# A change to a kernel

A Trainium2 kernel in Tile for eight cores. Each change is traced through the code before it is run; then its result is given, and at the end why.

## The inputs

From the reference program:

~~~python
kernel_name = 'mk_sandwich_d1_jaxref_r4_2019e7'
~~~

The reference program's inputs, by name, type and shape, before any split over the cores:

~~~text
L0_attn_x: bfloat16 [4, 1024, 512]
L0_attn_w_qkv: bfloat16 [1536, 512]
L0_attn_b_qkv: bfloat16 [1536]
L0_attn_w_out: bfloat16 [512, 512]
L0_attn_b_out: bfloat16 [512]
L0_ffn_router_weight: bfloat16 [8, 512]
L0_ffn_gate_up_proj: bfloat16 [8, 704, 512]
L0_ffn_down_proj: bfloat16 [8, 512, 352]
L0_ffn_sh_gate_w: bfloat16 [1408, 512]
L0_ffn_sh_up_w: bfloat16 [1408, 512]
L0_ffn_sh_down_w: bfloat16 [512, 1408]
L0_ffn_shared_gate_w: bfloat16 [1, 512]
~~~

## The kernel

This version passes the check below.

~~~python
import math
import ml_dtypes
import numpy as np
from concourse import bass, mybir
from concourse.libnrt import PhysicalAddress, get_dma_mask_from_physical, logical_to_physical_core_id
ALL = ("core_a", "core_b", "hbm")
BF = mybir.dt.bfloat16
HF = mybir.dt.float16
F32 = mybir.dt.float32
U32 = mybir.dt.uint32
I32 = mybir.dt.int32
ACT = mybir.ActivationFunctionType
ALU = mybir.AluOpType
AX = mybir.AxisListType
RG = [list(range(8))]
EPS = 1e-5
NT = 15
ROW = 514
FAR = 1 << 20
def input_shard_spec():
    return {
        "L0_attn_x": (("core_a", "core_b"), "hbm", None),
        "L0_ffn_gate_up_proj": (ALL, None, None),
        "L0_ffn_down_proj": (ALL, None, None),
        "L0_ffn_sh_gate_w": (ALL, None),
        "L0_ffn_sh_up_w": (ALL, None),
        "L0_ffn_sh_down_w": (ALL, None),
    }
def _consts():
    n_h = 16
    start = 2.0 ** (-(2.0 ** (-(math.log2(n_h) - 3))))
    slope = np.array([start ** (i + 1) for i in range(n_h)], dtype=np.float64)
    lam = np.exp(-slope)
    pos = np.arange(128, dtype=np.float64)
    diff = pos[None, :] - pos[:, None]
    mask = np.zeros((128, 4, 4, 128))
    qdec = np.zeros((128, 4, 128))
    lamn = np.zeros((128, 4, 4, 32))
    kdec = np.zeros((128, 16))
    for g in range(4):
        for j in range(4):
            h = 4 * g + j
            mask[:, j, g, :] = np.where(diff >= 0, lam[h] ** np.maximum(diff, 0), 0.0)
            qdec[32 * j : 32 * j + 32, g, :] = lam[h] ** (pos + 1.0)
            kdec[:, h] = lam[h] ** (127.0 - pos)
            for n in range(4):
                lamn[32 * j : 32 * j + 32, n, g, :] = lam[h] ** (128.0 * n)
    hf = np.float16
    ident_h = np.eye(128).astype(hf)
    upper = (pos[:, None] < pos[None, :]).astype(hf)
    ones_h = np.ones((128, 128), hf)
    hfc = np.concatenate(
        [ident_h, qdec.reshape(128, 512).astype(hf), upper, ones_h, mask.reshape(128, 2048).astype(hf)], axis=1
    )
    bfc = np.eye(128).astype(ml_dtypes.bfloat16)
    odd = np.zeros((128, 8))
    odd[:, 1::2] = 1.0
    iota8 = np.tile(np.arange(8.0), (128, 1))
    e = np.arange(8)
    tri = np.tile(((e[None, :] < e[:, None]) * 128.0).reshape(1, 64), (128, 1))
    thr = np.tile(np.arange(4) * 128.0, (128, 1))
    jv = np.tile(np.arange(16.0) * 128.0, (128, 1))
    fc = np.concatenate([lamn.reshape(128, 512), kdec, odd, iota8, tri, thr, jv], axis=1).astype(np.float32)
    pair = (np.arange(2)[None, :, None] * 512 + np.arange(4)[None, None, :] * 128 + np.arange(128)[:, None, None])
    pair = pair.reshape(128, 8).astype(np.uint32)
    init = np.zeros((128, ROW // 2), np.uint32)
    init[:, ROW // 2 - 1] = FAR
    return hfc, bfc, fc, pair, init
def kernel(tc, ins, outs):
    nc = tc.nc
    PE = mybir.EngineType.PE
    out = outs[0]
    x = ins["L0_attn_x"]
    hfc_np, bfc_np, fc_np, pair_np, init_np = _consts()
    hfc_d = nc.inline_tensor(hfc_np, name="hfc")
    bfc_d = nc.inline_tensor(bfc_np, name="bfc")
    fc_d = nc.inline_tensor(fc_np, name="fc")
    pair_d = nc.inline_tensor(pair_np, name="pairc")
    init_d = nc.inline_tensor(init_np, name="initc")
    hS = nc.dram_tensor("hS", [NT * 128, ROW], HF)
    yD = nc.dram_tensor("yD", [1024, 512], BF)
    with (
        tc.sbuf_pool(name="per", bufs=1) as per,
        tc.sbuf_pool(name="wk", bufs=2) as wk,
        tc.psum_pool(name="ps", bufs=4) as ps,
    ):
        att_cm = tc.sbuf_pool(name="att", bufs=1)
        att = att_cm.__enter__()
        pid = nc.vector.partition_id()
        def psum(shape, dt, name):
            return ps.tile(shape, dt, tag="ps", name=name)
        def psum2(shape, dt, name):
            return ps.tile(shape, dt, tag="sc", name=name)
        order = tc.manual_schedule()
        order.__enter__()
        xs = per.tile([128, 4, 512], BF, name="xs")
        xv = x[:, :, :].rearrange("a (t p) h -> p (a t) h", p=128)
        nc.sync.dma_start(out=xs[:, 0:1], in_=xv[:, 0:1])
        nc.scalar.dma_start(out=xs[:, 1:2], in_=xv[:, 1:2])
        nc.sync.dma_start(out=xs[:, 2:4], in_=xv[:, 2:4])
        hfc = per.tile([128, 2944], HF, name="hfc_s")
        nc.sync.dma_start(out=hfc[:, 0:128], in_=hfc_d[:, 0:128])
        b12 = att.tile([12, 128], BF, name="b12")
        nc.scalar.dma_start(out=b12[:], in_=ins["L0_attn_b_qkv"][:].rearrange("(a b) -> a b", a=12))
        bfc = per.tile([128, 128], BF, name="bfc_s")
        nc.scalar.dma_start(out=bfc[:], in_=bfc_d[:, :])
        wqkv = per.tile([128, 4, 1536], BF, tag="wqkv", name="wqkv")
        for part in (1, 2, 0):
            sl = slice(part * 512, part * 512 + 512)
            nc.sync.dma_start_transpose(out=wqkv[:, :, sl], in_=ins["L0_attn_w_qkv"][sl, :])
        vbias = att.tile([128, 512], BF, name="vbias")
        nc.sync.dma_start(out=vbias[:], in_=ins["L0_attn_b_qkv"][1024:1536].unsqueeze(0).broadcast_to([128, 512]))
        fc = per.tile([128, 512 + 16 + 8 + 8 + 64 + 4 + 16], F32, name="fc_s")
        nc.sync.dma_start(out=fc[:], in_=fc_d[:, :])
        m_gu = att.tile([128, 4, 2, 176], BF, name="m_gu")
        nc.sync.dma_start_transpose(out=m_gu[:, :, 0, :], in_=ins["L0_ffn_sh_gate_w"][:, :])
        nc.sync.dma_start_transpose(out=m_gu[:, :, 1, :], in_=ins["L0_ffn_sh_up_w"][:, :])
        m_egu = att.tile([128, 4, 704], BF, name="m_egu")
        nc.sync.dma_start_transpose(out=m_egu[:], in_=ins["L0_ffn_gate_up_proj"][0, :, :])
        nc.sync.dma_start(out=hfc[:, 896:2944], in_=hfc_d[:, 896:2944])
        m_sd = per.tile([128, 11, 64], BF, name="m_sd")
        nc.sync.dma_start_transpose(out=m_sd[:], in_=ins["L0_ffn_sh_down_w"][:, :])
        wout = att.tile([128, 4, 512], BF, name="wout")
        nc.sync.dma_start_transpose(out=wout[:], in_=ins["L0_attn_w_out"][:, :])
        nc.sync.dma_start(out=hfc[:, 128:896], in_=hfc_d[:, 128:896])
        ednat = att.tile([128, 4, 352], BF, name="ednat")
        nc.sync.dma_start(
            out=ednat[:], in_=ins["L0_ffn_down_proj"][0, :, :].rearrange("(a p) i -> p a i", p=128)
        )
        rwn = att.tile([9, 512], BF, name="rwn")
        nc.sync.dma_start(out=rwn[0:8, :], in_=ins["L0_ffn_router_weight"][:, :])
        nc.sync.dma_start(out=rwn[8:9, :], in_=ins["L0_ffn_shared_gate_w"][:, :])
        obias = att.tile([1, 512], BF, name="obias")
        nc.sync.dma_start(out=obias[:], in_=ins["L0_attn_b_out"][:].rearrange("(a b) -> a b", a=1))
        pairt = per.tile([128, 8], U32, name="pairt")
        nc.sync.dma_start(out=pairt[:], in_=pair_d[:, :])
        initt = att.tile([128, ROW // 2], U32, name="initt")
        nc.sync.dma_start(out=initt[:], in_=init_d[:, :])
        nc.sync.dma_start(
            out=hS[:, :].rearrange("(j p) r -> p j r", p=128),
            in_=initt[:].bitcast(HF).unsqueeze(1).broadcast_to([128, NT, ROW]),
        )
        ident = hfc[:, 0:128]
        qdec = hfc[:, 128:640].rearrange("p (g c) -> p g c", g=4)
        upper = hfc[:, 640:768]
        ones_h = hfc[:, 768:896]
        mask = hfc[:, 896:2944].rearrange("p (a b) -> p a b", a=4)
        lamn = fc[:, 0:512]
        kdec = fc[:, 512:528]
        oddt = fc[:, 528:536]
        iota8 = fc[:, 536:544]
        tri = fc[:, 544:608].rearrange("p (a b) -> p a b", a=8)
        thr = fc[:, 608:612]
        jv = fc[:, 612:628]
        neghalf = per.tile([128, 4], F32, name="neghalf")
        nc.gpsimd.memset(neghalf[:], -0.5)
        ones = per.tile([1, 128], BF, name="ones")
        nc.gpsimd.memset(ones[:], 1.0)
        bd = att.tile([128, 4, 4, 128], HF, name="bd")
        nc.gpsimd.memset(bd[:], 0.0)
        sloc = att.tile([128, 5, 128], F32, name="sloc")
        nc.gpsimd.memset(sloc[:, 0, :], 0.0)
        nc.scalar.activation(sloc[:, 4, 0:1], sloc[:, 0, 0:1], ACT.Silu)
        warm = psum([128, 512], F32, "warm")
        for _ in range(10):
            nc.tensor.matmul(warm[:], bd[:, 0, 0, :], bd[:, 0].rearrange("p g f -> p (g f)"), start=True, stop=True)
        a_gu = per.tile([128, 8, 8, 176], BF, name="a_gu")
        a_egu = per.tile([128, 8, 4, 704], BF, name="a_egu")
        a_ed = per.tile([128, 8, 3, 512], BF, name="a_ed")
        a_st = per.tile([128, 8, 128], HF, name="a_st")
        m_ed = att.tile([128, 3, 512], BF, name="m_ed")
        m_st = per.tile([128, 128], HF, name="m_st")
        def rstd_of(var, rstd, k):
            ve = wk.tile([128, k], F32, tag=f"ve{k}", name="ve")
            nc.vector.tensor_scalar_add(ve[:], var, EPS)
            nc.gpsimd.tensor_tensor(out=rstd, in0=ve[:], in1=neghalf[:, 0:k], op=ALU.pow)
        def stats(src, mv):
            st = wk.tile([128, 6], F32, tag="st", name="st", bufs=4)
            nc.vector.bn_stats(out=st[:], in_=src)
            nc.vector.bn_aggr(out=mv, in_=st[:])
        u = per.tile([128, 4, 512], HF, name="u")
        sh2 = per.tile([128, 4], F32, name="sh2")
        hT = per.tile([128, 4, 512], HF, name="hT")
        rw_s = per.tile([128, 4, 16], BF, name="rw_s")
        sig = per.tile([128, 4], F32, name="sig")
        w12 = per.tile([128, 2, 4], F32, name="w12")
        posu = per.tile([128, 2, 4], U32, name="posu")
        ej = per.tile([1, 16], I32, name="ej")
        if True:
            zk = att.tile([128, 2 * 4 * ROW], HF, tag="zk", name="zk")
            zT = zk[:, 0:2048].rearrange("p (a b) -> p a b", a=4)
            kd = zk[:, 2048:4096].rearrange("p (a b) -> p a b", a=4)
            mv1 = att.tile([128, 4, 2], F32, name="mv1")
            rs1 = att.tile([128, 4], F32, name="rs1")
            zs = []
            def znorm(t):
                z = wk.tile([128, 512], HF, tag="z", name="z", bufs=4)
                nc.vector.tensor_scalar(
                    out=z[:], in0=xs[:, t, :], scalar1=mv1[:, t, 0:1], scalar2=rs1[:, t : t + 1],
                    op0=ALU.subtract, op1=ALU.mult,
                )
                zs.append(z)
            stats(xs[:, 0, :], mv1[:, 0, :])
            stats(xs[:, 1, :], mv1[:, 1, :])
            rstd_of(mv1[:, 0:2, 1], rs1[:, 0:2], 2)
            stats(xs[:, 2, :], mv1[:, 2, :])
            stats(xs[:, 3, :], mv1[:, 3, :])
            rstd_of(mv1[:, 2:4, 1], rs1[:, 2:4], 2)
            for t in range(4):
                znorm(t)
            cc_cm = tc.collective(
                replica_groups=RG,
                shared_outs=[a_gu[:], a_egu[:], a_ed[:], a_st[:], m_gu[:], m_egu[:], m_sd[:]],
                sems=4,
            )
            cc = cc_cm.__enter__()
            sems = cc.sems
            def bcast(k, dst, src, pattern, cc=cc, sems=sems):
                inc = cc.remote_dma_broadcast_einops(dst, src, remote_sem=sems[k], repeat=pattern)
                cc.wait_inc(sems[k], inc, acquire=[dst])
            bt = psum2([128, 12], BF, "bt")
            nc.tensor.transpose(bt[:], b12[:], bfc[0:12, 0:12])
            bcol = att.tile([128, 12], F32, name="bcol")
            nc.scalar.copy(bcol[:], bt[:])
            for t in range(4):
                tp = psum([128, 4, 128], HF, "tp")
                for hc in range(4):
                    nc.tensor.transpose(tp[:, hc, :], zs[t][:, hc * 128 : hc * 128 + 128], ident)
                if t < 3:
                    nc.scalar.copy(zT[:, :, t * 128 : t * 128 + 128], tp[:])
                else:
                    nc.vector.tensor_copy(zT[:, :, t * 128 : t * 128 + 128], tp[:])
            qT = att.tile([128, 4, 512], HF, name="qT")
            qdT = att.tile([128, 4, 512], HF, name="qdT")
            kT = att.tile([128, 4, 512], HF, name="kT")
            vv = att.tile([128, 4, 512], HF, name="vv")
            for g in range(4):
                pk = psum2([128, 512], F32, "pk")
                for hc in range(4):
                    nc.tensor.matmul(
                        pk[:], wqkv[:, hc, 512 + g * 128 : 640 + g * 128], zT[:, hc, :], start=hc == 0, stop=hc == 3
                    )
                nc.scalar.activation(kT[:, g, :], pk[:], ACT.Identity, bias=bcol[:, 4 + g : 5 + g])
            def vproj(t):
                pv = psum([128, 512], F32, "pv")
                for hc in range(4):
                    nc.tensor.matmul(
                        pv[:], zT[:, hc, t * 128 : t * 128 + 128], wqkv[:, hc, 1024:1536], start=hc == 0, stop=hc == 3
                    )
                nc.vector.tensor_tensor(out=vv[:, t, :], in0=pv[:], in1=vbias[:], op=ALU.add)
            def kdecay(n):
                tk = psum2([128, 16, 32], HF, "tk")
                for g in range(4):
                    nc.tensor.transpose(
                        tk[:, 4 * g : 4 * g + 4, :].rearrange("p a b -> p (a b)"), kT[:, g, n * 128 : n * 128 + 128], ident
                    )
                nc.vector.tensor_tensor(
                    out=kd[:, n, :].rearrange("p (h d) -> p h d", h=16),
                    in0=tk[:],
                    in1=kdec.unsqueeze(2).broadcast_to([128, 16, 32]),
                    op=ALU.mult,
                )
            def qproj(g, half):
                ts = slice(half * 256, half * 256 + 256)
                pq = psum([128, 256], F32, "pq")
                for hc in range(4):
                    nc.tensor.matmul(
                        pq[:], wqkv[:, hc, g * 128 : g * 128 + 128], zT[:, hc, ts], start=hc == 0, stop=hc == 3
                    )
                nc.scalar.activation(qT[:, g, ts], pq[:], ACT.Identity, bias=bcol[:, g : g + 1])
            def qdecay(half):
                ts = slice(half * 256, half * 256 + 256)
                for g in range(4):
                    nc.vector.tensor_tensor(
                        out=qdT[:, g, ts].rearrange("p (n c) -> p n c", n=2),
                        in0=qT[:, g, ts].rearrange("p (n c) -> p n c", n=2),
                        in1=qdec[:, g : g + 1, :].broadcast_to([128, 2, 128]),
                        op=ALU.mult,
                    )
            vproj(0)
            for t in range(1, 4):
                kdecay(t - 1)
                vproj(t)
            kdecay(3)
            qproj(0, 0)
            qproj(1, 0)
            up = psum2([128, 4, 4, 32], F32, "up")
            for n in range(4):
                for h in range(16):
                    hs = slice(h * 32, h * 32 + 32)
                    j = h % 4
                    nc.tensor.matmul(
                        up[32 * j : 32 * j + 32, n, h // 4, :], kd[:, n, hs], vv[:, n, hs], start=True, stop=True
                    )
            qproj(2, 0)
            qproj(3, 0)
            nc.vector.tensor_copy(sloc[:, 1, :], up[:, 0].rearrange("p g d -> p (g d)"))
            for n in range(1, 4):
                tmp = wk.tile([128, 128], F32, tag="stmp", name="stmp")
                nc.vector.tensor_mul(tmp[:], sloc[:, n, :], lamn[:, 128:256])
                nc.vector.tensor_add(sloc[:, n + 1, :], tmp[:], up[:, n].rearrange("p g d -> p (g d)"))
            nc.vector.tensor_copy(m_st[:], sloc[:, 4, :])
            bcast(1, a_st[:], m_st[:], "R p f -> S p R f")
            bcast(0, a_gu[:], m_gu[:].rearrange("p a b k -> p (a b) k"), "R p a k -> S p a R k")
            bcast(2, a_egu[:], m_egu[:], "R p a k -> S p R a k")
            par = att.tile([128, 1], F32, name="par")
            nc.vector.tensor_copy(par[:], oddt[:, bass.ds(pid, 1)])
            lamp = att.tile([128, 512], HF, name="lamp")
            nc.scalar.activation(lamp[:], lamn, ACT.Copy, scale=par[:])
            mvo = att.tile([128, 4, 2], F32, name="mvo")
            r2 = att.tile([128, 4], F32, name="r2")
            mvu = att.tile([128, 4, 2], F32, name="mvu")
            r3 = att.tile([128, 4], F32, name="r3")
            sTms, oaccs, aTs, pos_ = {}, {}, {}, {}
            def scores(n):
                cs = slice(n * 128, n * 128 + 128)
                if n < 2:
                    sTm = sTms[n] = att.tile([128, 4, 512], HF, name=f"sTm{n}")
                else:
                    if n == 2:
                        sTms["late"] = per.tile([128, 2, 4, 512], HF, tag="wqkv", name="sTm_late")
                    sTm = sTms[n] = sTms["late"][:, n - 2]
                sc = [psum2([128, 4, 128], F32, f"sc{j}") for j in range(4)]
                for j in range(4):
                    rw = slice(32 * j, 32 * j + 32)
                    for g in range(4):
                        nc.tensor.matmul(sc[j][:, g, :], kT[rw, g, cs], qT[rw, g, cs], start=True, stop=True)
                for j in range(4):
                    src = sc[j][:].rearrange("p g c -> p (g c)")
                    if True:
                        raw = att.tile([128, 512], HF, tag="raw", name="raw", bufs=2)
                        nc.scalar.copy(raw[:], src)
                        nc.vector.tensor_tensor(out=sTm[:, j, :], in0=raw[:], in1=mask[:, j, :], op=ALU.mult)
            def intra(n):
                oacc = oaccs[n] = psum([128, 4, 128], F32, "oacc")
                for j in (0, 1, 2, 3):
                    for g in range(4):
                        h = 4 * g + j
                        nc.tensor.matmul(
                            oacc[32 * j : 32 * j + 32, g, :],
                            vv[:, n, h * 32 : h * 32 + 32],
                            sTms[n][:, j, g * 128 : g * 128 + 128],
                            start=g == 0, stop=False, skip_group_check=True,
                        )
            def states():
                carry = att.tile([128, 4, 128], HF, name="carry")
                nc.vector.tensor_tensor(
                    out=carry[:], in0=a_st[:, bass.ds(pid & 6, 1), :].broadcast_to([128, 4, 128]),
                    in1=lamp[:].rearrange("p (n f) -> p n f", n=4), op=ALU.mult,
                )
                for j in range(4):
                    rw = slice(32 * j, 32 * j + 32)
                    nc.vector.tensor_tensor(
                        out=bd[rw].rearrange("p n g f -> p (n g) f")[:, :, 32 * j : 32 * j + 32],
                        in0=carry[rw].rearrange("p n (g d) -> p (n g) d", g=4),
                        in1=sloc[rw, 0:4].rearrange("p n (g d) -> p (n g) d", g=4),
                        op=ALU.add,
                    )
            def inter(n):
                cs = slice(n * 128, n * 128 + 128)
                for g in range(4):
                    nc.tensor.matmul(
                        oaccs[n][:, g, :], bd[:, n, g, :], qdT[:, g, cs], start=False, stop=g == 3, skip_group_check=True
                    )
                aT = aTs[n] = att.tile([128, 4, 128], HF, tag="aT", name="aT", bufs=2)
                nc.scalar.copy(aT[:], oaccs[n][:])
            def proj(t):
                po = pos_[t] = psum([128, 512], F32, "po")
                nc.tensor.matmul(po[:], ones[:], obias[:], start=True, stop=False)
                for g in range(4):
                    nc.tensor.matmul(po[:], aTs[t][:, g, :], wout[:, g, :], start=False, stop=g == 3)
                stats(po[:], mvo[:, t, :])
                rstd_of(mvo[:, t, 1:2], r2[:, t : t + 1], 1)
            def resid(t):
                nc.vector.scalar_tensor_tensor(
                    out=u[:, t, :], in0=pos_[t][:], scalar=r2[:, t : t + 1], in1=xs[:, t, :], op0=ALU.mult, op1=ALU.add
                )
                stats(u[:, t, :], mvu[:, t, :])
                rstd_of(mvu[:, t, 1:2], r3[:, t : t + 1], 1)
            nms = {}
            def norm(t):
                nm = wk.tile([128, 1], F32, tag="nm", name="nm")
                nc.vector.scalar_tensor_tensor(
                    out=nm[:], in0=mvu[:, t, 0:1], scalar=-1.0, in1=r3[:, t : t + 1], op0=ALU.mult, op1=ALU.mult
                )
                nc.scalar.activation(
                    hrow[:, 0, t, 0:512], u[:, t, :], ACT.Identity, bias=nm[:], scale=r3[:, t : t + 1]
                )
                nc.vector.scalar_tensor_tensor(
                    out=sh2[:, t : t + 1], in0=mvo[:, t, 0:1], scalar=-1.0, in1=r2[:, t : t + 1],
                    op0=ALU.mult, op1=ALU.mult,
                )
                nc.gpsimd.tensor_copy(hrow[:, 1, t, 0:512], hrow[:, 0, t, 0:512])
            def htrans(t):
                tp2 = psum([128, 4, 128], HF, "tp2")
                for hc in range(4):
                    nc.tensor.transpose(tp2[:, hc, :], hrow[:, 0, t, hc * 128 : hc * 128 + 128], ident)
                nc.scalar.copy(hT[:, :, t * 128 : t * 128 + 128], tp2[:])
            gv = a_gu[:].rearrange("p a r k -> p a (r k)")
            acts = []
            def shared_gu(half, lo, hi):
                if not acts:
                    acts.append(per.tile([128, 11, 512], BF, tag="wqkv", name="act"))
                act = acts[0]
                ts = slice(half * 256, half * 256 + 256)
                for b in range(lo, hi):
                    bs = slice(b * 128, b * 128 + 128)
                    pg = psum2([128, 256], F32, "pg")
                    pu = psum2([128, 256], F32, "pu")
                    for hc in range(4):
                        nc.tensor.matmul(pg[:], gv[:, 2 * hc, bs], hT[:, hc, ts], start=hc == 0, stop=hc == 3)
                    for hc in range(4):
                        nc.tensor.matmul(pu[:], gv[:, 2 * hc + 1, bs], hT[:, hc, ts], start=hc == 0, stop=hc == 3)
                    sg = wk.tile([128, 256], BF, tag="sg", name="sg", bufs=2)
                    nc.scalar.activation(sg[:], pg[:], ACT.Silu)
                    nc.vector.tensor_mul(act[:, b, ts], pu[:], sg[:])
            def own_down():
                for b, lo in enumerate((0, 128, 224)):
                    td = psum([128, 4, 128], BF, "td")
                    for a in range(4):
                        nc.tensor.transpose(td[:, a, :], ednat[:, a, lo : lo + 128], bfc[:])
                    nc.scalar.copy(m_ed[:, b, :], td[:].rearrange("p a b -> p (a b)"))
                nc.gpsimd.memset(m_ed[0:32, 2, :], 0.0)
                rT = psum([128, 4, 16], BF, "rT")
                for hc in range(4):
                    nc.tensor.transpose(rT[:, hc, 0:9], rwn[:, hc * 128 : hc * 128 + 128], bfc[0:9, 0:9])
                nc.scalar.copy(rw_s[:, :, 0:9], rT[:, :, 0:9])
            hrow_t = att.tile([128, 2 * 4 * ROW], HF, tag="zk", name="hrow")
            hrow = hrow_t[:].rearrange("p (k t r) -> p k t r", k=2, t=4)
            nc.gpsimd.tensor_copy(
                hrow.rearrange("p k t r -> p (k t) r")[:, :, 512:514].bitcast(U32), pairt[:].unsqueeze(2)
            )
            scores(0)
            for g in range(4):
                qproj(g, 1)
            qdecay(0)
            scores(1)
            own_down()
            bcast(3, a_ed[:], m_ed[:], "R p a k -> S p R a k")
            intra(0)
            qdecay(1)
            states()
            scores(2)
            inter(0)
            intra(1)
            inter(1)
            proj(0)
            scores(3)
            proj(1)
            resid(0)
            intra(2)
            inter(2)
            proj(2)
            norm(0)
            resid(1)
            intra(3)
            inter(3)
            proj(3)
            htrans(0)
            norm(1)
            resid(2)
            htrans(1)
            norm(2)
            resid(3)
            shared_gu(0, 0, 2)
            htrans(2)
            norm(3)
            shared_gu(0, 2, 4)
            htrans(3)
            lg = psum([128, 4, 16], F32, "lg")
            for t in range(4):
                for hc in range(4):
                    nc.tensor.matmul(
                        lg[:, t, 0:9], hT[:, hc, t * 128 : t * 128 + 128], rw_s[:, hc, 0:9], start=hc == 0, stop=hc == 3
                    )
            ls = att.tile([128, 4, 16], F32, name="ls")
            nc.vector.tensor_copy(ls[:, :, 0:9], lg[:, :, 0:9])
            mx = att.tile([128, 4, 8], F32, name="mx")
            mi = att.tile([128, 4, 8], U32, name="mi")
            for t in range(4):
                nc.vector.max(out=mx[:, t, :], in_=ls[:, t, 0:8])
                nc.vector.max_index(out=mi[:, t, :], in_max=mx[:, t, :], in_values=ls[:, t, 0:8])
            mif = att.tile([128, 2, 4], F32, name="mif")
            nc.vector.tensor_copy(mif[:], mi[:, :, 0:2].rearrange("p t k -> p k t"))
            oh = att.tile([128, 2, 4, 8], F32, name="oh")
            nc.vector.tensor_tensor(
                out=oh[:].rearrange("p k t e -> p (k t) e"),
                in0=iota8.unsqueeze(1).broadcast_to([128, 8, 8]),
                in1=mif[:].rearrange("p k t -> p (k t)").unsqueeze(2).broadcast_to([128, 8, 8]),
                op=ALU.is_equal,
            )
            ms = att.tile([128, 4, 8], HF, name="ms")
            nc.vector.tensor_add(ms[:], oh[:, 0], oh[:, 1])
            shared_gu(0, 4, 6)
            rk = psum([128, 8, 8], F32, "rk")
            rkv = rk[:].rearrange("p a b -> p (a b)")
            msv = ms[:].rearrange("p a b -> p (a b)")
            tt = psum([128, 8], F32, "tt")
            for t in range(4):
                nc.tensor.matmul(tt[:], ones_h, ms[:, t, :], start=t == 0, stop=t == 3)
            nc.tensor.matmul(rkv[:, 0:32], upper, msv, start=True, stop=False, skip_group_check=True)
            for s in range(1, 4):
                nc.tensor.matmul(
                    rkv[:, 8 * s : 32], ones_h, msv[:, 0 : 32 - 8 * s], start=False, stop=s == 3, skip_group_check=True
                )
            cmp_ = att.tile([128, 8, 4], F32, name="cmp_")
            nc.vector.tensor_tensor(
                out=cmp_[:], in0=tt[:].unsqueeze(2).broadcast_to([128, 8, 4]),
                in1=thr.unsqueeze(1).broadcast_to([128, 8, 4]), op=ALU.is_gt,
            )
            ntl = att.tile([128, 8], F32, name="ntl")
            nc.vector.tensor_reduce(out=ntl[:], in_=cmp_[:], axis=AX.X, op=ALU.add)
            cs_ = att.tile([128, 8, 8], F32, name="cs_")
            nc.vector.tensor_tensor(out=cs_[:], in0=tri, in1=ntl[:].unsqueeze(1).broadcast_to([128, 8, 8]), op=ALU.mult)
            base = att.tile([128, 8], F32, name="base")
            nc.vector.tensor_reduce(out=base[:], in_=cs_[:], axis=AX.X, op=ALU.add)
            slot = att.tile([128, 4, 8], F32, name="slot")
            nc.vector.tensor_tensor(
                out=slot[:], in0=rk[:, 0:4, :], in1=base[:].unsqueeze(1).broadcast_to([128, 4, 8]), op=ALU.add
            )
            prod = att.tile([128, 2, 4, 8], F32, name="prod")
            nc.vector.tensor_tensor(
                out=prod[:].rearrange("p k t e -> p k (t e)"),
                in0=oh[:].rearrange("p k t e -> p k (t e)"),
                in1=slot[:].rearrange("p t e -> p (t e)").unsqueeze(1).broadcast_to([128, 2, 32]),
                op=ALU.mult,
            )
            posf = att.tile([128, 8], F32, name="posf")
            nc.vector.tensor_reduce(
                out=posf[:], in_=prod[:].rearrange("p k t e -> p (k t) e"), axis=AX.X, op=ALU.add
            )
            nc.vector.tensor_copy(posu[:].rearrange("p k t -> p (k t)"), posf[:])
            order.__exit__(None, None, None)
            scat = []
            for t in range(4):
                for k in range(2):
                    i = nc.gpsimd.indirect_dma_start(
                        out=hS[:, :],
                        out_offset=bass.IndirectOffsetOnAxis(ap=posu[:, k, t : t + 1], axis=0),
                        in_=hrow[:, k, t, :],
                        in_offset=None,
                    )
                    for p in scat:
                        tc.declare_no_dep(i.ins, p.ins, reason="slots are unique")
                    scat.append(i)
            shared_gu(0, 6, 11)
            ende = att.tile([1, 8], F32, name="ende")
            nc.vector.scalar_tensor_tensor(
                out=ende[:], in0=ntl[0:1], scalar=128.0, in1=base[0:1], op0=ALU.mult, op1=ALU.add
            )
            ecmp = att.tile([1, 16, 8], F32, name="ecmp")
            nc.vector.tensor_tensor(
                out=ecmp[:], in0=ende[:].unsqueeze(1).broadcast_to([1, 16, 8]),
                in1=jv[0:1].unsqueeze(2).broadcast_to([1, 16, 8]), op=ALU.is_le,
            )
            ejf = att.tile([1, 16], F32, name="ejf")
            nc.vector.tensor_reduce(out=ejf[:], in_=ecmp[:], axis=AX.X, op=ALU.add)
            nc.vector.tensor_scalar_min(ej[:], ejf[:], 7.0)
            dm = att.tile([128, 4], F32, name="dm")
            nc.vector.tensor_sub(dm[:], mx[:, :, 0], mx[:, :, 1])
            th = att.tile([128, 8], F32, name="th")
            nc.scalar.activation(th[:, 0:4], dm[:], ACT.Tanh, scale=0.5)
            nc.scalar.activation(th[:, 4:8], ls[:, :, 8], ACT.Tanh, scale=0.5)
            nc.vector.tensor_scalar(out=w12[:, 0], in0=th[:, 0:4], scalar1=0.5, scalar2=0.5, op0=ALU.mult, op1=ALU.add)
            nc.vector.tensor_scalar(out=w12[:, 1], in0=th[:, 0:4], scalar1=-0.5, scalar2=0.5, op0=ALU.mult, op1=ALU.add)
            nc.vector.tensor_scalar(out=sig[:], in0=th[:, 4:8], scalar1=0.5, scalar2=0.5, op0=ALU.mult, op1=ALU.add)
            shared_gu(1, 0, 11)
        cc_cm.__exit__(None, None, None)
        att_cm.__exit__(None, None, None)
        ffn_cm = tc.sbuf_pool(name="ffn", bufs=1, reuse_waits="tile")
        ffn = ffn_cm.__enter__()
        a_sd = ffn.tile([128, 11, 8, 64], BF, name="a_sd")
        if True:
            act = acts[0]
            dg = ffn.tile([128, 2, 4, 128], HF, name="dg")
            for k in range(2):
                for t in range(4):
                    nc.vector.tensor_scalar_mul(dg[:, k, t, :], ident, w12[:, k, t : t + 1])
            XT = ffn.tile([128, 4, NT * 128], HF, name="XT")
            ids = ffn.tile([128, NT, 2], HF, name="ids")
            tick = ffn.tile([1, 4], HF, name="tick")
            for q, (lo, hi) in enumerate(((0, 256), (256, 640), (640, 1280), (1280, 1920))):
                nc.sync.dma_start_transpose(out=XT[:, :, lo:hi], in_=hS[lo:hi, 0:512])
                if q == 1:
                    nc.sync.dma_start(out=ids[:], in_=hS[:, 512:514].rearrange("(j p) r -> p j r", p=128))
            _, evals = nc.values_load_multi_w_load_instructions(
                ej[0:1, 0:NT], engines=[PE], min_val=0, max_val=7,
                skip_runtime_bounds_check_because="ej counts experts and is clamped to 7",
            )
            ats = {}
            def gate_up(j):
                e = evals[j]
                eg = psum2([128, 352], F32, "eg")
                eu = psum2([128, 352], F32, "eu")
                for hc in range(4):
                    nc.tensor.matmul(
                        eg[:], XT[:, hc, j * 128 : j * 128 + 128], a_egu[:, bass.ds(e, 1), hc, 0:352], start=hc == 0, stop=hc == 3
                    )
                for hc in range(4):
                    nc.tensor.matmul(
                        eu[:], XT[:, hc, j * 128 : j * 128 + 128], a_egu[:, bass.ds(e, 1), hc, 352:704], start=hc == 0, stop=hc == 3
                    )
                es = ffn.tile([128, 352], BF, tag="es", name="es", bufs=3)
                nc.scalar.activation(es[:], eg[:], ACT.Silu)
                at = ats[j] = ffn.tile([128, 352], BF, tag="at", name="at", bufs=3)
                nc.vector.tensor_mul(at[:], eu[:], es[:])
            yscat, aT2s = [], {}
            def atrans(j):
                ap_ = psum([128, 3, 128], BF, "ap_")
                for b, lo in enumerate((0, 128, 224)):
                    nc.tensor.transpose(ap_[:, b, :], ats[j][:, lo : lo + 128], bfc[:])
                aT2 = aT2s[j] = ffn.tile([128, 3, 128], BF, tag="aT2", name="aT2", bufs=3)
                nc.vector.tensor_copy(aT2[:], ap_[:])
            def down(j):
                e = evals[j]
                py = psum([128, 512], F32, "py")
                for b in range(3):
                    nc.tensor.matmul(py[:], aT2s[j][:, b, :], a_ed[:, bass.ds(e, 1), b, :], start=b == 0, stop=b == 2)
                ys = ffn.tile([128, 512], BF, tag="ys", name="ys", bufs=4)
                nc.scalar.copy(ys[:], py[:])
                i = nc.gpsimd.indirect_dma_start(
                    out=yD[:, :],
                    out_offset=bass.IndirectOffsetOnAxis(ap=ids[:, j, :].bitcast(U32), axis=0),
                    in_=ys[:],
                    in_offset=None,
                    bounds_check=1023,
                    oob_is_err=False,
                )
                for p in yscat:
                    tc.declare_no_dep(i.ins, p.ins, reason="pair rows are unique")
                yscat.append(i)
            for j in range(NT):
                gate_up(j)
                if j == 0:
                    for q, lo in enumerate((0, 256, 640, 1280)):
                        nc.gpsimd.tensor_copy(tick[:, q : q + 1], XT[0:1, 0, lo : lo + 1])
                    cc2 = tc.collective(replica_groups=RG, shared_outs=[a_sd[:], tick[:]], sems=1)
                    cc = cc2.__enter__()
                    bcast(0, a_sd[:], m_sd[:], "R p a k -> S p a R k", cc, cc.sems)
                    cc2.__exit__(None, None, None)
                if j >= 1:
                    atrans(j - 1)
                if j >= 2:
                    down(j - 2)
            atrans(NT - 1)
            down(NT - 2)
        a_out = a_egu[:].rearrange("p a b c -> p (a b c)")[:, 0:16384].rearrange("p (t r h) -> p t r h", t=4, r=8)
        with tc.collective(replica_groups=RG, shared_outs=[a_out], sems=4) as cc:
            sems = cc.sems
            Y = ffn.tile([128, 2, 4, 512], BF, name="Y")
            yv = yD[:, :].rearrange("(k t p) h -> p k t h", k=2, p=128)
            shs = {}
            def shared_down(t):
                pd = psum2([128, 512], F32, "pd")
                for b in range(11):
                    nc.tensor.matmul(
                        pd[:], act[:, b, t * 128 : t * 128 + 128], a_sd[:, b].rearrange("p r k -> p (r k)"),
                        start=b == 0, stop=b == 10,
                    )
                s_ = shs[t] = ffn.tile([128, 512], BF, tag="shs", name="s_", bufs=4)
                nc.scalar.activation(s_[:], pd[:], ACT.Identity, scale=sig[:, t : t + 1])
            ov = out[:, :, :].rearrange("b (s t p) h -> t p (b s) h", s=2, p=128)
            pfs, yos = {}, {}
            mv4 = ffn.tile([128, 4, 2], F32, name="mv4")
            r4 = ffn.tile([128, 4], F32, name="r4")
            def combine(t):
                pf = pfs[t] = psum([128, 512], F32, "pf")
                nc.tensor.matmul(pf[:], bfc[:], shs[t][:], start=True, stop=False)
                for k in range(2):
                    nc.tensor.matmul(pf[:], dg[:, k, t, :], Y[:, k, t, :], start=False, stop=k == 1)
                stats(pf[:], mv4[:, t, :])
                rstd_of(mv4[:, t, 1:2], r4[:, t : t + 1], 1)
            def emit(t):
                nb = wk.tile([128, 1], F32, tag="nm", name="nb")
                nc.vector.scalar_tensor_tensor(
                    out=nb[:], in0=mv4[:, t, 0:1], scalar=-1.0, in1=r4[:, t : t + 1], op0=ALU.mult, op1=ALU.mult
                )
                nc.vector.tensor_add(nb[:], nb[:], sh2[:, t : t + 1])
                fn = ffn.tile([128, 512], F32, tag="fn", name="fn", bufs=2)
                nc.scalar.activation(fn[:], pfs[t][:], ACT.Identity, bias=nb[:], scale=r4[:, t : t + 1])
                nc.vector.tensor_add(a_out[:, t, 0], fn[:], u[:, t, :])
                for arm in tc.SwitchCoreId([mybir.EngineType.Pool, mybir.EngineType.SP]):
                    rank = arm.logical % 8
                    chip = [
                        logical_to_physical_core_id(arm.logical - rank + r, arm.node_id_4, trn_type="TRN2")
                        for r in range(8)
                    ]
                    if rank:
                        pa = PhysicalAddress.from_phys(chip[0], node_id=arm.node_id_4)
                        cc.remote_dma(
                            a_out[:, t, rank], a_out[:, t, 0], remote_sem=sems[t], pid=pa.pnc, routing_id=pa.rid,
                            dma_engine_mask=get_dma_mask_from_physical(chip[rank], chip[0]),
                        )
                    else:
                        if t == 0:
                            cc.wait_entry_barrier(synchronizes=[a_out[:, :, 1:8]])
                        inc = sum(get_dma_mask_from_physical(c, chip[0]).bit_count() for c in chip[1:])
                        cc.wait_inc(sems[t], inc, acquire=[a_out[:, t, 1:8]])
                        nc.sync.dma_start(out=ov[t], in_=a_out[:, t])
            down(NT - 1)
            for t in range(4):
                nc.sync.dma_start(out=Y[:, :, t, :], in_=yv[:, :, t, :])
            with tc.manual_schedule(engines={PE, mybir.EngineType.Activation, mybir.EngineType.DVE}):
                shared_down(0)
                shared_down(1)
                combine(0)
                emit(0)
                shared_down(2)
                combine(1)
                emit(1)
                shared_down(3)
                combine(2)
                emit(2)
                combine(3)
                emit(3)
        ffn_cm.__exit__(None, None, None)
~~~

## The check

Each version is built for the chip and then run in the instruction-level simulator with its race detector on. The run must end, and the outputs must be finite and agree with the reference within bounds. A version can fail by a data race, a semaphore race, a deadlock, NaN or inf, wrong values, a read of memory that it has not written, or a refusal by the build. The simulator fills memory that was never written with NaN and refuses most reads of bytes that still belong to an earlier tile. Tile gives a tile its slot at its first write; tiles of one tag take their slots in the order in which the code first writes them, while other ready work may be reordered; a deadlock over slots is found when the kernel is built.

## Change 1, to the kernel above

~~~diff
--- before.py
+++ after.py
@@ -306,13 +306,16 @@
             par = att.tile([128, 1], F32, name="par")
             nc.vector.tensor_copy(par[:], oddt[:, bass.ds(pid, 1)])
             lamp = att.tile([128, 512], HF, name="lamp")
-            nc.scalar.activation(lamp[:], lamn, ACT.Copy, scale=par[:])
+            nc.vector.tensor_scalar_mul(lamp[:], lamn, par[:])
             mvo = att.tile([128, 4, 2], F32, name="mvo")
             r2 = att.tile([128, 4], F32, name="r2")
             mvu = att.tile([128, 4, 2], F32, name="mvu")
             r3 = att.tile([128, 4], F32, name="r3")
             sTms, oaccs, aTs, pos_ = {}, {}, {}, {}
-            def scores(n):
+            def fill(bank, k):
+                for _ in range(k):
+                    nc.tensor.matmul(bank, wout[:, 0, 0:128], wout[:, 0, :], start=True, stop=True, skip_group_check=True)
+            def scores(n, direct=False):
                 cs = slice(n * 128, n * 128 + 128)
                 if n < 2:
                     sTm = sTms[n] = att.tile([128, 4, 512], HF, name=f"sTm{n}")
@@ -327,12 +330,15 @@
                         nc.tensor.matmul(sc[j][:, g, :], kT[rw, g, cs], qT[rw, g, cs], start=True, stop=True)
                 for j in range(4):
                     src = sc[j][:].rearrange("p g c -> p (g c)")
-                    if True:
+                    if direct and j == 0:
+                        nc.vector.tensor_tensor(out=sTm[:, j, :], in0=src, in1=mask[:, j, :], op=ALU.mult)
+                    else:
                         raw = att.tile([128, 512], HF, tag="raw", name="raw", bufs=2)
                         nc.scalar.copy(raw[:], src)
                         nc.vector.tensor_tensor(out=sTm[:, j, :], in0=raw[:], in1=mask[:, j, :], op=ALU.mult)
-            def intra(n):
+            def intra(n, k=0):
                 oacc = oaccs[n] = psum([128, 4, 128], F32, "oacc")
+                fill(oacc[:].rearrange("p g c -> p (g c)"), k)
                 for j in (0, 1, 2, 3):
                     for g in range(4):
                         h = 4 * g + j
@@ -348,14 +354,16 @@
                     out=carry[:], in0=a_st[:, bass.ds(pid & 6, 1), :].broadcast_to([128, 4, 128]),
                     in1=lamp[:].rearrange("p (n f) -> p n f", n=4), op=ALU.mult,
                 )
+                tot = att.tile([128, 4, 128], HF, name="tot")
+                nc.vector.tensor_add(tot[:], carry[:], sloc[:, 0:4])
                 for j in range(4):
                     rw = slice(32 * j, 32 * j + 32)
-                    nc.vector.tensor_tensor(
-                        out=bd[rw].rearrange("p n g f -> p (n g) f")[:, :, 32 * j : 32 * j + 32],
-                        in0=carry[rw].rearrange("p n (g d) -> p (n g) d", g=4),
-                        in1=sloc[rw, 0:4].rearrange("p n (g d) -> p (n g) d", g=4),
-                        op=ALU.add,
-                    )
+                    dst = bd[rw].rearrange("p n g f -> p (n g) f")[:, :, 32 * j : 32 * j + 32]
+                    src = tot[rw].rearrange("p n (g d) -> p (n g) d", g=4)
+                    if j < 3:
+                        nc.vector.tensor_copy(dst, src)
+                    else:
+                        nc.scalar.copy(dst, src)
             def inter(n):
                 cs = slice(n * 128, n * 128 + 128)
                 for g in range(4):
@@ -364,20 +372,31 @@
                     )
                 aT = aTs[n] = att.tile([128, 4, 128], HF, tag="aT", name="aT", bufs=2)
                 nc.scalar.copy(aT[:], oaccs[n][:])
-            def proj(t):
-                po = pos_[t] = psum([128, 512], F32, "po")
+            sto, stu = {}, {}
+            def proj(t, k=0):
+                po = pos_[t] = psum([128, 512], F32, "po") if t < 2 else psum2([128, 512], F32, "po")
+                fill(po[:], k)
                 nc.tensor.matmul(po[:], ones[:], obias[:], start=True, stop=False)
                 for g in range(4):
                     nc.tensor.matmul(po[:], aTs[t][:, g, :], wout[:, g, :], start=False, stop=g == 3)
-                stats(po[:], mvo[:, t, :])
-                rstd_of(mvo[:, t, 1:2], r2[:, t : t + 1], 1)
-            def resid(t):
+            def rsqrt(dst, var):
+                rstd_of(var, dst, 1)
+            def bs_o(t):
+                sto[t] = wk.tile([128, 6], F32, tag="st", name="st", bufs=4)
+                nc.vector.bn_stats(out=sto[t][:], in_=pos_[t][:])
+            def ag_o(t):
+                nc.vector.bn_aggr(out=mvo[:, t, :], in_=sto[t][:])
+                rsqrt(r2[:, t : t + 1], mvo[:, t, 1:2])
+            def mk_u(t):
                 nc.vector.scalar_tensor_tensor(
                     out=u[:, t, :], in0=pos_[t][:], scalar=r2[:, t : t + 1], in1=xs[:, t, :], op0=ALU.mult, op1=ALU.add
                 )
-                stats(u[:, t, :], mvu[:, t, :])
-                rstd_of(mvu[:, t, 1:2], r3[:, t : t + 1], 1)
-            nms = {}
+            def bs_u(t):
+                stu[t] = wk.tile([128, 6], F32, tag="st", name="st", bufs=4)
+                nc.vector.bn_stats(out=stu[t][:], in_=u[:, t, :])
+            def ag_u(t):
+                nc.vector.bn_aggr(out=mvu[:, t, :], in_=stu[t][:])
+                rsqrt(r3[:, t : t + 1], mvu[:, t, 1:2])
             def norm(t):
                 nm = wk.tile([128, 1], F32, tag="nm", name="nm")
                 nc.vector.scalar_tensor_tensor(
@@ -414,13 +433,16 @@
                     sg = wk.tile([128, 256], BF, tag="sg", name="sg", bufs=2)
                     nc.scalar.activation(sg[:], pg[:], ACT.Silu)
                     nc.vector.tensor_mul(act[:, b, ts], pu[:], sg[:])
-            def own_down():
-                for b, lo in enumerate((0, 128, 224)):
-                    td = psum([128, 4, 128], BF, "td")
-                    for a in range(4):
-                        nc.tensor.transpose(td[:, a, :], ednat[:, a, lo : lo + 128], bfc[:])
-                    nc.scalar.copy(m_ed[:, b, :], td[:].rearrange("p a b -> p (a b)"))
-                nc.gpsimd.memset(m_ed[0:32, 2, :], 0.0)
+            def own_down(b):
+                lo = (0, 128, 224)[b]
+                td = psum([128, 4, 128], BF, "td")
+                for a in range(4):
+                    nc.tensor.transpose(td[:, a, :], ednat[:, a, lo : lo + 128], bfc[:])
+                nc.scalar.copy(m_ed[:, b, :], td[:].rearrange("p a b -> p (a b)"))
+                if b == 2:
+                    nc.gpsimd.memset(m_ed[0:32, 2, :], 0.0)
+                    bcast(3, a_ed[:], m_ed[:], "R p a k -> S p R a k")
+            def router_w():
                 rT = psum([128, 4, 16], BF, "rT")
                 for hc in range(4):
                     nc.tensor.transpose(rT[:, hc, 0:9], rwn[:, hc * 128 : hc * 128 + 128], bfc[0:9, 0:9])
@@ -430,42 +452,60 @@
             nc.gpsimd.tensor_copy(
                 hrow.rearrange("p k t r -> p (k t) r")[:, :, 512:514].bitcast(U32), pairt[:].unsqueeze(2)
             )
-            scores(0)
+            scores(0, True)
             for g in range(4):
                 qproj(g, 1)
             qdecay(0)
-            scores(1)
-            own_down()
-            bcast(3, a_ed[:], m_ed[:], "R p a k -> S p R a k")
-            intra(0)
+            scores(1, True)
             qdecay(1)
+            intra(0, 3)
             states()
             scores(2)
+            intra(1, 4)
             inter(0)
-            intra(1)
             inter(1)
+            scores(3)
             proj(0)
-            scores(3)
-            proj(1)
-            resid(0)
-            intra(2)
+            proj(1, 2)
+            bs_o(0)
+            intra(2, 2)
             inter(2)
-            proj(2)
-            norm(0)
-            resid(1)
+            bs_o(1)
+            ag_o(0)
+            proj(2, 2)
+            ag_o(1)
             intra(3)
             inter(3)
-            proj(3)
+            mk_u(0)
+            bs_o(2)
+            bs_u(0)
+            ag_o(2)
+            ag_u(0)
+            proj(3, 2)
+            mk_u(1)
+            bs_o(3)
+            bs_u(1)
+            ag_o(3)
+            norm(0)
+            ag_u(1)
+            mk_u(2)
+            own_down(0)
+            bs_u(2)
+            own_down(1)
             htrans(0)
             norm(1)
-            resid(2)
+            ag_u(2)
+            mk_u(3)
+            own_down(2)
+            bs_u(3)
             htrans(1)
             norm(2)
-            resid(3)
-            shared_gu(0, 0, 2)
+            ag_u(3)
+            router_w()
+            shared_gu(0, 0, 1)
+            norm(3)
             htrans(2)
-            norm(3)
-            shared_gu(0, 2, 4)
+            shared_gu(0, 1, 2)
             htrans(3)
             lg = psum([128, 4, 16], F32, "lg")
             for t in range(4):
~~~

### Trace

1. Hunks in order.
 - `lamp` moves from ScalarE to VectorE.
 - `fill(bank, k)` is new: k matmuls of `wout` into a bank.
 - `scores` gains `direct`: for j == 0 VectorE reads the `sc` bank itself and skips `raw`.
 - `intra` gains k fills.
 - `states` gains `tot`, [128,4,128] fp16, and four copies into `bd`, the last on ScalarE.
 - `proj` takes tag `ps` for t < 2 and `sc` for t >= 2; its statistics split into `bs_o`, `ag_o`, `mk_u`, `bs_u`, `ag_u`, with `sto`/`stu` under tag `st`.
 - `own_down(b)` does one block; its b == 2 call holds the memset and `bcast(3, ...)`; `router_w` is split off.
 - The call list is reordered, and the early `shared_gu` ranges change.

2. `lamp`: `nc.vector.tensor_scalar_mul(lamp[:], lamn, par[:])`. `lamn` is [128,512] fp32 in SBUF and `par` is [128,1] fp32, a legal per-partition scalar. `par` is written on the line above. The value equals the old product, and the operand is legal.

3. Does a fill corrupt an accumulation? In `intra(0, 3)`, three full-bank matmuls with `start=True, stop=True` set bits on all four quadrants. Then j = 0, g = 0 has `start=g == 0` on partitions 0-31; as the Trainium skill's page on PSUM states, this clears the bits of the whole bank on that quadrant. So g = 1, 2, 3 overwrite. The same happens for j = 1, 2 and 3. `inter` then adds everywhere. In `proj`, the `ones`/`obias` matmul has `start=True` over all 128 partitions. Fill values vanish in both cases. `wout` is filled by its transposing DMA before, and the stationary [128,128] and moving [128,512] slices fit one bank.

4. `direct`: `in0=src` is the only PSUM operand, `mask` is in SBUF, and the output is fp16 in SBUF. ScalarE reads other banks, `sc[1..3]`. `raw` has two buffers and now gets three tiles per direct call, each read by VectorE in order. Legal.

5. `states`: `tot` = `carry` + `sloc[:, 0:4]`, both [128,4,128] in SBUF starting at partition 0. The copies keep source and destination on the same rows, 32j onward. For j = 3 ScalarE writes partitions 96-127 of `bd`; Tile orders `inter` after it. `bd` outside the diagonal blocks still holds the memset zeros. Same result, rounded to fp16 as before.

6. Space: `tot` adds 1024 bytes per partition. Padding each tile to 32 bytes, `per` comes to 129760, `wk` to 6464 and `att` to 72128, for 208352 in all. Against about 208 KiB, about 4,500 bytes remain. It fits.

7. Slots of `ps` (four): oacc0, oacc1, po0, po1. oacc2 needs oacc0's slot, freed by `nc.scalar.copy(aT[:], oaccs[n][:])` in `inter(0)`, earlier in the list. oacc3 takes oacc1's after `inter(1)`. `td` of `own_down(0)` takes one freed by `inter(2)` or `mk_u(0)`, both earlier. Slots of `sc`: po2 follows `scores(3)`, whose banks drain through ScalarE and VectorE. po2 and po3 are freed by `mk_u(2)` and `mk_u(3)`, before `pg`/`pu` of the first `shared_gu`. `aT` has two buffers: aT2 waits for `proj(0)`, aT3 for `proj(1)`, both earlier. No cycle.

8. `st` has four buffers. First writes run o0, o1, o2, u0, o3, u1, u2, u3, and the aggregate of each follows soon; at most two are live. Every `mk_u(t)` follows `ag_o(t)`, every `bs_u(t)` follows `mk_u(t)`, and `norm(t)` follows `ag_u(t)`. `htrans(0..3)` each follow their `norm`. Orders hold.

9. `bcast(3, ...)` moved later. It sits in the b == 2 call, after blocks 0 and 1 were copied and after the memset of `m_ed[0:32, 2, :]`. It is still inside the `cc_cm` collective, and `sems[3]` has one send and one wait as before. No core's send of it depends on another core's wait for it, so cores cannot block each other there. `router_w()` writes `rw_s` before `lg` reads it.

10. Now the `shared_gu` ranges, run by hand. The old list was `(0, 0, 2)`, `(0, 2, 4)`, then `(0, 4, 6)` and `(0, 6, 11)`: b = 0..10 for half 0. The new list is `shared_gu(0, 0, 1)` and `shared_gu(0, 1, 2)`. Does another line supply b = 2 and 3? The later lines, outside the diff, are still `shared_gu(0, 4, 6)`, `shared_gu(0, 6, 11)` and `shared_gu(1, 0, 11)`. The last writes `ts` = 256:512 only. So `nc.vector.tensor_mul(act[:, b, ts], pu[:], sg[:])` never runs for `act[:, 2:4, 0:256]`, and nothing else writes `act`.

11. Who reads those bytes? `shared_down(0)` runs `for b in range(11)` with `act[:, b, t * 128 : t * 128 + 128]` as the stationary operand. For t = 0, b = 2 it reads columns 0:128 of an unwritten block, and again at b = 3; t = 1 does the same with 128:256. Row offsets: b = 2 is bytes 2048-2559 and b = 3 is bytes 3072-3583 of the slot. `act` has tag `wqkv` with one buffer, and its slot held `wqkv` and then `sTm_late`, which is 8192 bytes per partition. The bytes therefore still belong to the earlier tile, and the simulator refuses such a read. They are not fresh NaN memory, and the refusal precedes any wrong sum.

12. Weighing: hazards over fills, slots, statistics and the moved broadcast closed. The gap in half 0 is certain on every schedule, since no write exists to order. No build rule or deadlock was found ahead of it. The forecast is a stop at `shared_down(0)`, b = 2, on a read of bytes of `act` that still hold `sTm_late`; were the read let through, the first 256 tokens would be wrong.

Verdict before the run: it reads memory that it has not written, or goes out of bounds (chance of passing: 3 in 100).

### Result

The version read memory that it had not written, or went out of bounds.

~~~text
concourse.bass_interp.WorkerFailure: Worker process crashed during simulation: 2 (exit code 1), 6 (exit code 1), 7 (exit code 1)
Worker 2 raised RuntimeError: Attempt to read data for sbuf tensor act_841 (id: 110) accessed memory that's potentially conflicting with
- sTm_late_559 (line 324, id: 78)
(The other workers' errors are in this exception's `raised`, and on stderr.)
~~~

## Trying a fix

Steps 10 and 11 found this fault: worker 2's refusal names act_841 (id: 110) over sTm_late_559 (line 324, id: 78), the unwritten b = 2 and 3 of half 0. The range after `ms` must start at 2, which leaves the change's shortened early calls intact.

~~~diff
--- before.py
+++ after.py
@@ -532,5 +532,5 @@
             ms = att.tile([128, 4, 8], HF, name="ms")
             nc.vector.tensor_add(ms[:], oh[:, 0], oh[:, 1])
-            shared_gu(0, 4, 6)
+            shared_gu(0, 2, 6)
             rk = psum([128, 8, 8], F32, "rk")
             rkv = rk[:].rearrange("p a b -> p (a b)")
~~~

Half 0 now runs 0:1, 1:2, 2:6 and 6:11, so each of the 11 blocks is written once before `shared_down`. `hT` columns 0:256 are ready by then. The four extra `sc` tiles drain through Silu and the multiply in pairs, and no SBUF is added. What remains is a fault in the fills, the split statistics or the later broadcast that the refusal hid; steps 3 to 9 make that unlikely. Chance of passing: 93 in 100.

The patched version passed the check.

The pass confirms that half 0's missing blocks were the fault and that nothing else in the change fails the check; the patched version was not run on a chip. The patch cures it, since `shared_gu(0, 2, 6)` computes the absent blocks, and gives up no part of the change. "must start at 2" is too strong: by the code `shared_gu(0, 1, 4)` for the second early call also closes the gap, though it lengthens that call.

## Why change 1 failed

The deciding rule is the check's own: most reads of bytes that still belong to an earlier tile are refused, and this one was. No order between engines can help where no write exists.

Before the change the four calls for half 0, 0-2, 2-4, 4-6 and 6-11, met end to end and covered all 11 blocks.

A chip would be harmed too: by the code, leftover bytes would enter the shared-expert sum of the first 256 tokens (not run).

The trace in hindsight. Step 10 decided it, by listing the block ranges of half 0 and finding 2 and 3 without a writer; step 11 followed them to the reader and named the earlier tile, which the run confirms. Step 7 is loose in one clause: `scores(3)` is not called with `direct`, so only ScalarE reads its banks, while VectorE reads `raw`. The failing run already shows that the build accepted the space and the slot order. The patched version's pass, with the same fills, `states` and moved broadcast, closes those doubts for the simulator only, and tests none of those hunks alone. That the stop falls at `shared_down(0)`, b = 2, is likely; the message prints no instruction.

To carry over. When a change re-divides ranged calls that together fill a tile, list every range, unchanged calls outside the diff included, and match their union to the range the reader loops over.
